# A change to a kernel

A Trainium2 kernel in raw Bass. Each change is traced through the code before it is run; then its result is given, and at the end why.

## The inputs

From the reference program:

~~~python
kernel_name = 'mk_adj_preln_d2_adj_r2_67c38e'
_drawn_inputs = setup_inputs
def setup_inputs(seed: int=0):
    np.random.seed(seed)
    _w = jnp.asarray
    def _rec_inputs():
        import jax
        import jax.numpy as jnp
        _gk = jax.random.key(seed)
        x = -0.006082 + 1.001 * jax.random.normal(jax.random.fold_in(_gk, 1), (8192, 64), jnp.float32)
        _w = (1.0 + jnp.arange(8192, dtype=jnp.float32)) ** (-0.5)
        _w = _w / _w.mean()
        _pij = jnp.clip(0.000244141 * _w[:, None] * _w[None, :], 0.0, 1.0)
        _a = jax.random.uniform(jax.random.fold_in(_gk, 2), (8192, 8192)) < _pij
        adj = _a.astype(jnp.int32)
        return (x, adj)
    x, adj = _rec_inputs()
    def _L0_gnn_setup():
        import jax, jax.numpy as jnp
        import numpy as np
        ALPHA = 0.2
        NEG_INF = -9000000000000000.0
        key = jax.random.key(seed)
        k1, k2, k3, k4 = jax.random.split(key, 4)
        N, F_IN, F_OUT = (512, 64, 64)
        h = jax.random.normal(k1, (N, F_IN), dtype=jnp.float32)
        adj = jax.random.randint(k2, (N, N), 0, 2, dtype=jnp.int32)
        lim_W = 1.414 * np.sqrt(6.0 / (F_IN + F_OUT))
        W = jax.random.uniform(k3, (F_IN, F_OUT), minval=-lim_W, maxval=lim_W, dtype=jnp.float32)
        lim_a = 1.414 * np.sqrt(6.0 / (2 * F_OUT + 1))
        a = jax.random.uniform(k4, (2 * F_OUT, 1), minval=-lim_a, maxval=lim_a, dtype=jnp.float32)
        return {'h': h, 'adj': adj, 'W': W, 'a': a}
    _L0_gnn_all = _L0_gnn_setup()
    _L0_gnn_in = {k: v for k, v in _L0_gnn_all.items() if k in ('W', 'a')}
    del _L0_gnn_all
    def _L1_gnn_setup():
        import jax, jax.numpy as jnp
        import numpy as np
        ALPHA = 0.2
        MASK_VAL = -9000000000000000.0
        key = jax.random.key(seed)
        k1, k2, k3 = jax.random.split(key, 3)
        N, D = (4096, 64)
        h = jax.random.normal(k1, (N, D), dtype=jnp.float32)
        adj = jax.random.randint(k2, (N, N), 0, 2, dtype=jnp.int32)
        a = jax.random.normal(k3, (2 * D, 1), dtype=jnp.float32) * (1.414 / np.sqrt(D))
        return {'h': h, 'adj': adj, 'a': a}
    _L1_gnn_all = _L1_gnn_setup()
    _L1_gnn_in = {k: v for k, v in _L1_gnn_all.items() if k in ('a',)}
    del _L1_gnn_all
    return {'x': x, 'adj': adj, 'L0_gnn_W': _L0_gnn_in['W'], 'L0_gnn_a': _L0_gnn_in['a'], 'L1_gnn_a': _L1_gnn_in['a']}
def setup_inputs(seed=0):
    import zlib
    import numpy as np
    out = dict(_drawn_inputs(seed))
    spreads = {}
    factors = {}
    for name, (base, spread) in spreads.items():
        noise = np.random.default_rng([zlib.crc32(name.encode()), seed]).standard_normal(out[name].shape)
        drawn = base * np.exp(spread * noise) if base else spread * noise
        out[name] = jnp.asarray(drawn.astype(out[name].dtype))
    for name, factor in factors.items():
        out[name] = (out[name] * factor).astype(out[name].dtype)
    return out
~~~

## The kernel

This version passes the check below. Parts that the changes do not touch are left out, as marked.

~~~python
import concourse.bass as bass
from concourse import mybir
from contextlib import ExitStack
F32 = mybir.dt.float32
F16 = mybir.dt.float16
I32 = mybir.dt.int32
U32 = mybir.dt.uint32
I16 = mybir.dt.int16
ALU = mybir.AluOpType
ACT = mybir.ActivationFunctionType
AX = mybir.AxisListType
P = 128
ALPHA = 0.2
EPS = 1e-5
MASKED = -9.0e15
# ... lines 16 to 20 left out
SEG = 4
# ... lines 22 to 34 left out
    return sum(c for _, c in units_of(t))
# ... lines 36 to 39 left out
    for u, (_, c) in enumerate(units_of(t)):
# ... lines 41 to 45 left out
    return sum(r for r, _ in (units_of(t)[:-1] if t == 0 else units_of(t)))
# ... lines 47 to 50 left out
def score_steps(t):
    return len(segments_of(t)) + (len(segments_of(t)) > 1)
class Tile:
    def __init__(self, t, i=0):
        def so_far(of, tiles=None, per_turn=RING):
            return sum(of(k) for k in (range(t) if tiles is None else tiles)) + i * (per_turn * of(t))
        self.static, self.t = t, i * RING + t
        self.par, self.ring = t % 2, t % RING
        self.pair = i * (RING // 2) + t // 2
        self.units, self.chunks, self.groups = units_of(t), chunks_of(t), groups_of(t)
        self.segments, self.levels = segments_of(t), levels_of(t)
        self.slots = 8 * sum(r for r, _ in self.units)
        self.chunk = so_far(chunks_of)
        self.unit = so_far(lambda k: len(units_of(k)))
        self.segment = so_far(lambda k: len(segments_of(k)))
        self.group = so_far(groups_of)
        self.group_static = sum(groups_of(k) for k in range(t))
        self.ring_chunks = so_far(chunks_of, range(t % RING, t, RING), 1)
        self.take_step = so_far(take_steps)
        self.score_step = so_far(score_steps)
    def groups_until(self, back):
        return self.group - sum(groups_of(k) for k in range(self.static - back + 1, self.static))
class Window:
    def __init__(self, s, i, tiles):
        self.s, self.i, self.tiles = s, i, tiles
    def back(self, k):
        return Tile(self.s - k, self.i) if 0 <= self.s - k < self.tiles else None
def each_step(eng, tiles, lag, step, start=0):
# ... lines 79 to 86 left out
def gat_kernel(nc, x_d, adj_d, w_d, a0_d, a1_d, out_d):
    N, D = x_d.shape
    NT = N // P
# ... lines 90 to 93 left out
    NU = sum(len(units_of(t)) for t in range(NT))
# ... lines 95 to 109 left out
    with ctx:
        def sb(name, shape, dt=F32):
            return ctx.enter_context(nc.sbuf_tensor(name, shape, dt))
        def sem(name):
            return ctx.enter_context(nc.semaphore(name))
# ... lines 115 to 129 left out
        before = sb("before", [P, P])
# ... lines 131 to 160 left out
        reach = sb("reach", [P, NU])
# ... lines 162 to 168 left out
        mask = sb("mask", [P, SEG * P])
        leaky = sb("leaky", [P, SEG * P])
        scores = [sb(f"scores{r}", [P, chunks_in(r, 1) * P]) for r in range(RING)]
        top = sb("top", [P, 8])
        shift = [sb(f"shift{b}", [P, 1]) for b in range(2)]
        den = sb("den", [P, RING])
        no_edge = sb("no_edge", [P, 2])
        rec = sb("rec", [P, 2])
# ... lines 177 to 208 left out
        consts, dve_c = sem("consts_made"), sem("dve_const_step")
        x_in, w_in, x_again = sem("x_in"), sem("w_in"), sem("x_again")
        adj_in = [sem(f"adj_in{b}") for b in range(2)]
        casts, packs, counted = sem("signs_made"), sem("halves_packed"), sem("edges_counted")
        summed, placed, edged = sem("starts_summed"), sem("places_made"), sem("edges_packed")
        indexed, firsts = sem("indices_made"), sem("firsts_copied")
        dve_t, dve_i, dve_f = sem("dve_take_step"), sem("dve_index_step"), sem("dve_fault_step")
        fault_made, fault_sum, flag_made = sem("fault_made"), sem("fault_summed"), sem("flag_made")
# ... lines 217 to 225 stand in the diff
        class Table:
            def __init__(self, n):
                def s(name):
                    return sem(f"{name}_t{n}")
                self.n, self.layer = n, {0: 0, 2: 0, 3: 1}[n]
                self.step, self.act, self.var, self.root, self.h = (
                    s("dve_step"), s("act_step"), s("var_made"), s("root_made"), s("h_made"))
                self.wT_ps, self.wT, self.wa_ps, self.wa = s("wT_ps"), s("wT"), s("wa_ps"), s("wa")
                self.hT_ps, self.hT, self.rows_ps, self.rows = s("hT_ps"), s("hT"), s("rows_ps"), s("rows")
                self.mean_ps, self.mean, self.stored = s("mean_ps"), s("mean"), s("stored")
        class Attention:
            def __init__(self, n):
                def s(name):
                    self.signals.append(sem(f"{name}_{n}"))
                    return self.signals[-1]
                self.n, self.signals = n, []
                self.index_copied, self.rows_in = s("index_copied"), [s(f"rows_in{r}") for r in range(RING)]
                self.s2T_turned, self.s2T_made, self.s2_spread = s("s2T_turned"), s("s2T_made"), s("s2_spread")
                self.slope_made, self.distance_made, self.s2_read = (
                    s("slope_made"), s("distance_made"), s("s2_read"))
                self.masked, self.dve, self.shifted, self.probs = (
                    s("masked"), s("dve_score_step"), s("shifted"), s("probs_made"))
                self.turned, self.turned_copied, self.group_summed = (
                    s("turned"), s("turned_copied"), s("group_summed"))
                self.copied = s("sums_copied")
        class Dense:
            def __init__(self, n, spare=None):
                def s(name):
                    return spare.signals.pop() if spare else sem(f"dense_{name}_{n}")
                self.n = n
                self.s2, self.adj, self.dve, self.shifted, self.probs = (
                    s("s2"), s("adj_in"), s("dve_step"), s("shifted"), s("probs"))
                self.turned, self.copied, self.summed, self.done = s("turned"), s("copied"), s("summed"), s("done")
                self.post, self.neg, self.exp, self.x_in, self.x_out = s("post"), s("neg"), s("exp"), s("x_in"), s("x_out")
        first_table, dense_tables = Table(0), [Table(2), Table(3)]
        layers = [Attention(0), Attention(1)]
# ... lines 262 to 269 stand in the diff
            def wait(self):
                self.eng.wait_ge(self.s, self.base + self.n)
                if self.gated:
# ... lines 273 to 278 stand in the diff
        def col(ap, at, n=1):
            return ap[:, bass.ds(at, n)]
        def tiles_of(ap3, t, n=1):
            return ap3[:, bass.ds(t, n), :]
        def head_of(ap):
            return ap[0:HEAD * P, :].rearrange("(t p) d -> p t d", p=P)
# ... lines 285 to 288 left out
        def rows_dma(eng, to_dram, ap_d, ap3, s):
            for part, view in ((slice(0, HEAD), head_of(ap_d)), (slice(HEAD, NT), tail_of(ap_d))):
                a, b = (view, ap3[:, part, :]) if to_dram else (ap3[:, part, :], view)
                eng.dma_start(a, b).then_inc(s, 16)
        def scores_of(tile):
            return big_scores if tile.static == 0 else scores[tile.ring][:, 0:tile.chunks * P]
# ... lines 295 to 297 left out
        def _(sp):
            def load_tile(w):
                cur = w.back(0)
                if cur:
                    if cur.static >= 2:
                        sp.wait_ge(casts, cur.t * 2 - 2)
                    src = adj_head[w.s] if w.s < HEAD else adj_tail[w.i * RING + (w.s - HEAD)]
# ... lines 305 to 311 stand in the diff
                    else:
                        dst = tail_of(table_d[1])[:, bass.ds(w.i * RING + (done.static - HEAD), 2), :]
                    sp.dma_start(dst, src).then_inc(pair_out, 16)
            def dense_loads(L, B):
                sp.wait_ge(B.rows, NT // 4)
                with nc.allow_non_contiguous_dma(reason="one column, on the dense path alone"):
# ... lines 318 to 321 left out
                for t in range(HEAD):
                    if t:
                        sp.wait_ge(L.done, t)
                    sp.dma_start(adj[0][:, :], adj_head[t]).then_inc(L.adj, 16)
                with sp.Fori(0, TAIL) as i:
                    sp.wait_ge(L.done, i + HEAD)
# ... lines 328 to 335 left out
            def step(w):
                load_tile(w)
                if w.s == 2:
                    sp.wait_ge(first_table.rows, NT // 4)
                    rows_dma(sp, True, table_d[0], table3[:, :, 0:RG], first_table.stored)
            each_step(sp, NT, 17, step)
            sp.wait_ge(pair_out, NT // 2 * 16)
            sp.wait_ge(flag_made, 1)
            dense = sp.value_load(flag[0:1, 0:1], min_val=0, max_val=1)
            with sp.If(dense < 1):
                def store(w):
                    done = w.back(3)
                    if done and w.s % RING == RING - 1:
                        sp.wait_ge(out_pairs, done.pair + 2)
                        src = x3[:, bass.ds(done.t, RING), :]
                        if done.static < HEAD:
                            dst = head_of(out_d)[:, done.static:done.static + RING, :]
# ... lines 353 to 373 left out
        def _(pool):
            G = nc.gpsimd
            def make_consts():
# ... lines 377 to 379 left out
                G.affine_select(out=identity[:, :], in_=identity[:, :], compare_op=ALU.not_equal, fill=1.0,
                                base=0, pattern=[[-1, P]], channel_multiplier=1).then_inc(consts, 1)
                G.affine_select(out=before[:, :], in_=before[:, :], compare_op=ALU.is_gt, fill=0.0,
                                base=0, pattern=[[1, P]], channel_multiplier=-1).then_inc(consts, 1)
                G.iota(word_no[:, :], [[1, WORDS]], base=-OFFSET, channel_multiplier=0,
                       allow_small_or_imprecise_dtypes=True).then_inc(consts, 1)
                G.iota(edge_no[:, :], [[1, KMAX + EMAX]], base=-KMAX, channel_multiplier=0,
# ... lines 387 to 390 left out
            def gather(L, cur):
                if cur.static >= RING:
                    pool.wait_ge(L.group_summed, cur.groups_until(RING))
                G.tensor_copy(index[cur.ring][:, 0:cur.chunks], col(index_all, cur.chunk, cur.chunks)
                              ).then_inc(L.index_copied, 1)
                pool.wait_ge(L.index_copied, cur.t + 1)
                gate(pool)
# ... lines 398 to 402 left out
            def reach_of(cur):
                n = len(cur.units)
                c = Steps(pool, pool_m, cur.t * 4, gated=True)
                count, first, half, mid, far = (
                    col(a, cur.unit, n) for a in (count_all, first_all, half_count, middle, reach))
                pool.wait_ge(firsts, cur.t + 1)
                gate(pool)
                c(G.tensor_tensor(half, count, halves[:, 0:n], ALU.mult))
                c.inc(G.tensor_tensor(far, half, quarters[:, 0:n], ALU.subtract))
                c(G.tensor_tensor(mid, halves[:, 0:n], half, ALU.subtract))
                c.inc(G.tensor_tensor(mid, mid, first, ALU.subtract))
            def sums(a):
# ... lines 415 to 421 stand in the diff
                    gate(pool)
                G.tensor_tensor(by_tile(pair_a[:, :]), acc3[:, r:r + 2, :],
                                rec[:, :].unsqueeze(2).to_broadcast(wide), ALU.mult).then_inc(pool_1, 1)
                G.tensor_tensor(by_tile(pair_b[:, :]), no_edge[:, :].unsqueeze(2).to_broadcast(wide),
                                mean_row[0][:, :].unsqueeze(1).to_broadcast(wide), ALU.mult
                                ).then_inc(pool_1, 1)
                c.n = 2
                c.wait()
                c(G.tensor_tensor(pair_a[:, :], pair_a[:, :], pair_b[:, :], ALU.add))
                G.tensor_scalar(pair_b[:, :], pair_a[:, :], 0.0, None, ALU.min).then_inc(neg_made, 1)
            def residual(a):
                c = Steps(pool, pool_2, a.pair * 3, gated=True)
                pool.wait_ge(exp_made, a.pair + 1)
                gate(pool)
                c.inc(G.tensor_scalar(pair_b[:, :], pair_b[:, :], -1.0, None, ALU.add))
                c(G.tensor_scalar(pair_a[:, :], pair_a[:, :], 0.0, None, ALU.max))
                c(G.tensor_tensor(pair_a[:, :], pair_a[:, :], pair_b[:, :], ALU.add))
                G.tensor_tensor(tiles_of(x3, a.t, 2), by_tile(pair_a[:, :]), tiles_of(x3, a.t, 2), ALU.add
                                ).then_inc(x1_made, 1)
            def normal(a):
                c = Steps(pool, pool_3, a.pair * 9, gated=True)
# ... lines 443 to 445 left out
                pool.wait_ge(root_made, a.pair + 1)
                gate(pool)
                if a.static:
                    c.wait()
                c.inc(G.tensor_tensor(by_tile(pair_h[:, :]), tiles_of(x3, a.t, 2),
                                      mean.unsqueeze(2).to_broadcast(wide), ALU.subtract))
                c.inc(G.tensor_scalar(v, var, EPS, None, ALU.add))
                c(G.tensor_tensor(z, root, root, ALU.mult))
                c(G.tensor_tensor(z, z, v, ALU.mult))
                c(G.tensor_scalar(z, z, -0.5, 1.5, ALU.mult, ALU.add))
                c(G.tensor_tensor(z, z, root, ALU.mult))
                c(G.tensor_tensor(by_tile(pair_h[:, :]), by_tile(pair_h[:, :]),
                                  z.unsqueeze(2).to_broadcast(wide), ALU.mult))
                c(G.tensor_scalar(pair_h[:, :], pair_h[:, :], 0.0, None, ALU.max))
                G.tensor_copy(table3[:, bass.ds(a.t, 2), 0:D], by_tile(pair_h[:, :])).then_inc(h_made, 1)
                c(G.tensor_tensor(h_sum[:, :], h_sum[:, :], pair_h[:, :], ALU.add))
            def step(w):
                if w.back(1):
                    reach_of(w.back(1))
                cur = w.back(2)
                if cur:
                    pool.wait_ge(indexed, cur.t + 1)
                    gather(layers[0], cur)
                if w.s % 2 and w.back(9):
                    residual(w.back(9))
                if w.s % 2 and w.back(7):
                    sums(w.back(7))
                if w.s % 2 == 0 and w.back(12):
                    normal(w.back(12))
# ... lines 475 to 482 left out
            with pool.If(dense < 1):
                pool.wait_ge(pair_out, NT // 2 * 16)
                each_step(pool, NT, RING, step2)
        @block.scalar
        def _(act):
# ... lines 488 to 516 left out
            def cast(cur, h):
                if h == 0:
                    act.wait_ge(adj_in[cur.par], cur.pair * 16 + 16)
                    if cur.static >= 2:
                        act.wait_ge(counted, cur.t - 1)
                if cur.static >= 1:
                    act.wait_ge(packs, cur.t * 2 - 1 + h)
                gate(act)
                A.activation(signs[h][:, :], adj[cur.par][:, h * HALF:(h + 1) * HALF], ACT.Sign,
                             accum_out=degree[cur.par][:, h:h + 1]).then_inc(casts, 1)
            def probs(L, t):
# ... lines 528 to 534 stand in the diff
                sc = scores_of(t)
                A.activation(sc, sc, ACT.Exp, bias=shift[t.par][:, :],
                             accum_out=den[:, t.ring:t.ring + 1]).then_inc(L.probs, 1)
            def copy_s2(L, t, k):
                n = t.segments[k][3]
                act.wait_ge(L.s2T_turned, t.segment + (k + 1))
                A.copy(s2T[0:n, :], s2T_ps[0:n, 0:P]).then_inc(L.s2T_made, 1)
            def slopes(L, t, k):
                u, c0, e0, n = t.segments[k]
                g, w = t.segment + k, n * P
                if t.static or k:
                    act.wait_ge(L.masked, g)
                act.wait_ge(L.s2_spread, g + 1)
                gate(act)
                A.activation(slope[:, 0:w], s2_ps[:, 0:w], ACT.Identity, bias=col(s1_slope[L.n], t.t),
                             scale=ALPHA).then_inc(L.slope_made, 1)
                A.activation(mask[:, 0:w], edge_no[:, KMAX + e0:KMAX + e0 + w], ACT.Abs,
                             bias=col(middle, t.unit + u)).then_inc(L.distance_made, 1)
            def copy_turned(L, t, k):
# ... lines 554 to 558 left out
                gate(act)
                A.copy(buffer[:, 0:n], turned_ps[:, 0:n]).then_inc(L.turned_copied, 1)
            def step(w):
                L = layers[0]
                cur, t3, t5 = w.back(0), w.back(3), w.back(5)
                if cur and w.s:
                    cast(cur, 0)
                    cast(cur, 1)
                if t3:
                    act.wait_ge(pool_m, t3.t * 4 + 4)
                    gate(act)
                    copy_s2(L, t3, 0)
                    slopes(L, t3, 0)
                if t5:
                    probs(L, t5)
                    copy_turned(L, t5, 0)
                if t3:
                    for k in range(1, len(t3.segments)):
                        copy_s2(L, t3, k)
                        slopes(L, t3, k)
                if t5:
                    for k in range(1, t5.groups):
                        copy_turned(L, t5, k)
                if w.s % 2 and w.back(9):
                    a = w.back(9)
                    act.wait_ge(neg_made, a.pair + 1)
                    A.activation(pair_b[:, :], pair_b[:, :], ACT.Exp).then_inc(exp_made, 1)
                if w.s % 2 == 0 and w.back(12):
                    a = w.back(12)
                    root = root2[a.ring // 2][:, :]
                    act.wait_ge(var_made, a.pair + 1)
                    if a.static >= 4:
                        act.wait_ge(pool_3, a.pair * 9 - 9)
                    gate(act)
                    A.activation(root, aggr[a.ring // 2][:, :].rearrange("p (t v) -> p t v", v=2)[:, :, 1],
                                 ACT.Ln, bias=eps[:, :]).then_inc(act_r, 1)
                    act.wait_ge(act_r, a.pair + 1)
                    A.activation(root, root, ACT.Exp, scale=-0.5).then_inc(root_made, 1)
            def step2(w):
                L = layers[1]
# ... lines 599 to 601 left out
                if t1:
                    probs(L, t1)
                if cur:
                    slopes(L, cur, 0)
                    for k in range(1, len(cur.segments)):
# ... lines 607 to 611 left out
            def dense_attend(L):
                with act.Fori(0, NT) as i:
                    act.wait_ge(L.shifted, i + 1)
                    gate(act)
                    A.activation(dense_scores, dense_scores, ACT.Exp, bias=shift[0][:, :],
                                 accum_out=den[:, 0:1]).then_inc(L.probs, 1)
# ... lines 618 to 629 left out
            make_table(B, range(NT // 8, NT // 4))
            mean(B)
            A.mul(s1_slope[0][:, :], table3[:, :, D + 1], ALPHA).then_inc(s1_made, 1)
            A.copy(s1[0][:, :], table3[:, :, D + 1]).then_inc(s1_made, 1)
            act.wait_ge(s1_made, 2)
            each_step(act, NT, 13, step)
# ... lines 636 to 642 stand in the diff
                act.wait_ge(s1_made, 3)
                each_step(act, NT, 1, step2)
            with act.If(dense > 0):
                for L, B in zip(dense_layers, dense_tables):
                    roots(B, 0, 1)
                    if L.n == 0:
# ... lines 649 to 656 left out
        def _(dve):
            V = nc.vector
            def make_consts():
                c = Steps(dve, dve_c)
                c.inc(V.memset(eps[:, :], EPS))
                c.inc(V.memset(mean_of[:, :], 1.0 / N))
                at = 0
                for t in range(HEAD):
                    for _, chunks in units_of(t):
                        c.inc(V.memset(room[:, at:at + 1], float(chunks * P)))
                        at += 1
                c.inc(V.memset(room[:, at:NU], float(TAIL_UNITS[0][1] * P)))
                dve.wait_ge(consts, 9)
                c.inc(V.tensor_copy(select[:, :].rearrange("k (c p) -> k c p", p=P),
                                    identity[0:SEG, 0:SEG].unsqueeze(2).to_broadcast((SEG, SEG, P))))
                for b in range(BITS):
                    c.inc(V.tensor_scalar(weights[:, b * P:(b + 1) * P], identity[:, :], float(1 << b),
                                          None, ALU.mult))
                c.wait()
                return c.n
            def normalise(B, k, n, src3, centred3, square3, out3):
                at, m = slice(k * (NT // n), (k + 1) * (NT // n)), NT // n
                c = Steps(dve, B.step, 12 * k)
                var, _, y, z, mean = (stat[:, j * NT:(j + 1) * NT][:, at] for j in range(5))
                wide = (P, m, D)
                src, centred, square, out = (a[:, at, :] for a in (src3, centred3, square3, out3))
                c(V.tensor_reduce(mean, src, AX.X, ALU.add))
                c(V.tensor_scalar(mean, mean, 1.0 / D, None, ALU.mult))
                c(V.tensor_tensor(centred, src, mean.unsqueeze(2).to_broadcast(wide), ALU.subtract))
                c(V.tensor_tensor(square, centred, centred, ALU.mult))
                c(V.tensor_reduce(var, square, AX.X, ALU.add))
                V.tensor_scalar(var, var, 1.0 / D, None, ALU.mult).then_inc(B.var, 1)
                dve.wait_ge(B.var, k + 1)
                c(V.tensor_scalar(mean, var, EPS, None, ALU.add))
                dve.wait_ge(B.root, k + 1)
                c(V.tensor_tensor(z, y, y, ALU.mult))
                c(V.tensor_tensor(z, z, mean, ALU.mult))
                c(V.tensor_scalar(z, z, -0.5, 1.5, ALU.mult, ALU.add))
                c(V.tensor_tensor(z, y, z, ALU.mult))
                c(V.tensor_tensor(centred, centred, z.unsqueeze(2).to_broadcast(wide), ALU.mult))
# ... lines 697 to 704 stand in the diff
                c(V.scalar_tensor_tensor(out=keys[:, :], in0=packed[cur.par][:, :], scalar=float(WORDS),
                                         in1=word_no[:, :], op0=ALU.mult, op1=ALU.add))
                src = keys
                for r in range(rounds):
                    best = found[:, 8 * r:8 * r + 8]
                    gate(dve)
                    c(V.max(best, src[:, :]))
                    if r < rounds - 1:
                        gate(dve)
# ... lines 714 to 719 left out
                c.inc(V.tensor_scalar(word_of[:, 0:n], f_i, WORDS - 1, None, ALU.bitwise_and))
# ... lines 721 to 724 left out
                for level in range(levels):
                    if cur.static == 0:
# ... lines 727 to 729 left out
                    c.inc(V.scalar_tensor_tensor(out=out.bitcast(I32), in0=b_i, scalar=EXPONENT,
# ... lines 731 to 736 left out
                c.wait()
                m = (levels - (cur.static == 0)) * n
                c(V.tensor_scalar(lower[:, 0:m], lower[:, 0:m], 0.25, None, ALU.max))
                last_rounds = cur.units[-1][0]
                at = n if cur.static == 0 else 0
                for r in range(last_rounds):
                    best = ranked[:, at + 8 * r:at + 8 * r + 8]
                    gate(dve)
                    c(V.max(best, lower[:, 0:m]))
                    if r < last_rounds - 1:
                        gate(dve)
# ... lines 748 to 751 left out
                c.inc(V.tensor_scalar(exponent[:, 0:n], r_i, 23 - (WORDS.bit_length() - 1), ((1 << 9) - 1) * WORDS,
                                      ALU.logical_shift_right, ALU.bitwise_and))
                c(V.tensor_scalar(column[:, 0:n], r_i, WORDS - 1, None, ALU.bitwise_and))
                if cur.static >= 2:
                    dve.wait_ge(edged, cur.unit - len(units_of(cur.static - 1)))
                c(V.tensor_scalar(pairs[:, :, 1], exponent[:, 0:n], 126.0 * WORDS, 0.0, ALU.subtract, ALU.max))
                k, nu = 0, len(cur.units)
                for u, (r, _) in enumerate(cur.units):
                    c.inc(V.tensor_scalar(valid[:, k:k + 8 * r], pairs[:, k:k + 8 * r, 1], 0.5, None,
                                          ALU.is_ge, ALU.add, accum_out=col(count_all, cur.unit + u)))
                    k += 8 * r
                c.wait()
                c.inc(V.tensor_tensor(pairs[:, :, 0], column[:, 0:n], valid[:, 0:n], ALU.mult))
                found_n = col(count_all, cur.unit)
                if nu > 1:
                    found_n = total[:, 0:1]
                    c(V.tensor_reduce(found_n, col(count_all, cur.unit, nu), AX.X, ALU.add))
                d = degree[cur.par]
                V.scalar_tensor_tensor(out=col(missed, cur.t), in0=d[:, 0:1], scalar=d[:, 1:2],
                                       in1=found_n, op0=ALU.add, op1=ALU.subtract).then_inc(counted, 1)
                assert c.n == take_steps(cur.static), (cur.static, c.n, take_steps(cur.static))
            def index_of(t):
                dve.wait_ge(edged, t.unit + len(t.units))
                if t.static:
                    dve.wait_ge(indexed, t.t)
# ... lines 777 to 785 stand in the diff
                V.tensor_copy(col(first_all, cur.unit, nu), starts_ps[:, 0:nu]).then_inc(firsts, 1)
                dve.wait_ge(firsts, cur.t + 1)
                for u, (r, chunks) in enumerate(cur.units):
                    if cur.static or u:
                        dve.wait_ge(edged, cur.unit + u)
                    V.tensor_scalar(place[:, 0:8 * r + chunks * P],
# ... lines 792 to 798 stand in the diff
                    dve.wait_ge(L.slope_made, g + 1)
# ... lines 800 to 884 stand in the diff
                c = Steps(dve, dve_f)
                dve.wait_ge(counted, NT)
                dve.wait_ge(firsts, NT)
                c.inc(V.tensor_reduce(fault[:, 0:1], missed[:, :], AX.X, ALU.max,
                                      apply_absolute_value=True))
                c(V.tensor_tensor(half_count[:, :], first_all[:, :], count_all[:, :], ALU.add))
                c(V.tensor_tensor(half_count[:, :], half_count[:, :], room[:, :], ALU.subtract))
                c.inc(V.tensor_reduce(fault[:, 1:2], half_count[:, :], AX.X, ALU.max))
                c(V.memset(fault[:, 3:4], 1.0))
                V.tensor_scalar(fault[:, 2:3], fault[:, 0:1], fault[:, 1:2], 0.0, ALU.max, ALU.is_gt
                                ).then_inc(fault_made, 1)
                dve.wait_ge(fault_sum, 1)
                V.tensor_scalar(flag[0:1, 0:1], edges_ps[0:1, 256:257], 0.0, None, ALU.is_gt
                                ).then_inc(flag_made, 1)
                dve.wait_ge(flag_made, 1)
            out_step = sem("dve_out_step")
# ... lines 901 to 910 stand in the diff
                                  mean_row[1][:, :].unsqueeze(1).to_broadcast(wide), ALU.mult))
                c(V.tensor_tensor(pair_a[:, :], pair_a[:, :], pair_b[:, :], ALU.add))
                x = tiles_of(x3, a.t, 2)
                V.scalar_tensor_tensor(out=x, in0=by_tile(pair_a[:, :]), scalar=0.0, in1=x, op0=ALU.max,
                                       op1=ALU.add).then_inc(out_pairs, 1)
                dve.wait_ge(out_pairs, a.pair + 1)
# ... lines 917 to 923 stand in the diff
                    dve.wait_ge(L.copied, w.back(2).t + 2)
                    finish(w.back(2))
            def dense_attend(L):
                BLK = SEG * P
                dve.wait_ge(L.s2, 48)
                per_tile = 1 + 3 * (N // BLK) + 1 + 2
                with dve.Fori(0, NT) as i:
                    c = Steps(dve, L.dve, i * per_tile)
                    dve.wait_ge(L.adj, i * 16 + 16)
                    c(V.tensor_scalar(dense_scores, adj[0][:, :], 0.0, MASKED, ALU.is_le, ALU.mult))
                    for k in range(N // BLK):
                        at = slice(k * BLK, (k + 1) * BLK)
                        c(V.tensor_scalar(slope[:, :], s2_row[:, at],
                                          table3[:, bass.ds(i, 1), D + 1], None, ALU.add))
                        c(V.scalar_tensor_tensor(out=leaky[:, :], in0=slope[:, :], scalar=ALPHA,
                                                 in1=slope[:, :], op0=ALU.mult, op1=ALU.max))
                        gate(dve)
                        c(V.tensor_tensor_reduce(
                            out=dense_scores[:, at], in0=leaky[:, :], in1=dense_scores[:, at],
                            scale=1.0, scalar=FLOOR, op0=ALU.add, op1=ALU.max,
                            accum_out=found[:, k:k + 1]))
                    c(V.tensor_reduce(top[:, 0:1], found[:, 0:N // BLK], AX.X, ALU.max))
                    V.tensor_scalar(shift[0][:, :], top[:, 0:1], -1.0, None, ALU.mult
                                    ).then_inc(L.shifted, 1)
                    for q in range(NT // 4):
                        dve.wait_ge(L.turned, i * (NT // 4) + (q + 1))
                        V.tensor_copy(probsT[0][:, :], turned_ps[:, :]).then_inc(L.copied, 1)
                    dve.wait_ge(L.summed, i + 1)
                    c.inc(V.tensor_copy(tiles_of(agg3, i), sum_ps[:, 0:D].unsqueeze(1)))
                    c.inc(V.tensor_copy(col(den_all, i), den[:, 0:1]))
                    c.wait()
                    dve.sem_inc(L.done, 1)
                    assert c.n == per_tile, c.n
            def dense_divide(L, c):
                none, r = stat[:, 0:NT], stat[:, NT:2 * NT]
                c(V.tensor_scalar(none, den_all[:, :], 0.5, None, ALU.is_lt))
                c(V.tensor_tensor(r, den_all[:, :], none, ALU.add))
                c(V.reciprocal(r, r))
                wide = (P, NT, D)
                c(V.tensor_tensor(agg3, agg3, r.unsqueeze(2).to_broadcast(wide), ALU.mult))
                c(V.tensor_tensor(by_tile(exp_b), none.unsqueeze(2).to_broadcast(wide),
                                  mean_row[L.n][:, :].unsqueeze(1).to_broadcast(wide), ALU.mult))
                c(V.tensor_tensor(agg[:, :], agg[:, :], exp_b, ALU.add))
            make_consts()
# ... lines 968 to 974 stand in the diff
            with dve.If(dense < 1):
                dve.wait_ge(h_total, 1)
                each_step(dve, NT, 2, step2)
            with dve.If(dense > 0):
                dve.wait_ge(x_again, 32)
                normalise(dense_tables[0], 0, 1, x3, by_tile(centred_b), by_tile(square_b), agg3)
                for L, B in zip(dense_layers, dense_tables):
                    dve.wait_ge(B.mean, 1)
                    dense_attend(L)
                    c = Steps(dve, L.post)
                    dense_divide(L, c)
                    if L.n == 0:
# ... lines 987 to 989 left out
                        c(V.scalar_tensor_tensor(out=agg[:, :], in0=exp_b, scalar=-1.0, in1=agg[:, :],
                                                 op0=ALU.add, op1=ALU.max))
                        c(V.tensor_tensor(agg[:, :], agg[:, :], x_b, ALU.add))
# ... lines 993 to 996 left out
                    else:
                        dve.wait_ge(L.x_in, 16)
                        V.scalar_tensor_tensor(out=agg[:, :], in0=agg[:, :], scalar=0.0, in1=x_b,
                                               op0=ALU.max, op1=ALU.add).then_inc(L.x_out, 1)
        @block.tensor
        def _(pe):
# ... lines 1003 to 1009 left out
            def make_table(B, quads, pieces):
                rhs, n = (w_sb[:, :], R) if B.layer == 0 else (a_sb[:, 2:4], 2)
                for q in quads:
                    pe.wait_ge(B.h, q * pieces // (NT // 4) + 1)
# ... lines 1014 to 1048 left out
            def pack_edges(t):
                slot, chunk = 0, 0
                for u, (r, chunks) in enumerate(t.units):
                    pe.wait_ge(placed, t.unit + (u + 1))
# ... lines 1053 to 1079 left out
            def turn_probs(L, t, k):
                if k == 0:
                    pe.wait_ge(L.probs, t.t + 1)
                if t.static or k:
                    pe.wait_ge(L.turned_copied, t.group + k)
                chunks, _ = place_of_group(t, k)
# ... lines 1086 to 1090 left out
            def sum_rows(L, t):
                for k in range(t.groups):
# ... lines 1093 to 1096 left out
                    if k == 0 and t.static:
                        pe.wait_ge(L.copied, t.t)
# ... lines 1099 to 1103 left out
            def step(w):
                L = layers[0]
                cur, t1, t3, t5 = (w.back(k) for k in (0, 1, 3, 5))
                if cur and w.s:
                    words_of(cur, 0)
                if t1:
                    starts(t1)
                if cur and w.s:
                    words_of(cur, 1)
                if t3:
                    turn_s2(L, t3, 0)
                    spread_s2(L, t3, 0)
                if t5:
                    turn_probs(L, t5, 0)
                if t1:
                    pack_edges(t1)
                if t3:
                    for k in range(1, len(t3.segments)):
                        turn_s2(L, t3, k)
                        spread_s2(L, t3, k)
                if t5:
                    sum_rows(L, t5)
# ... lines 1126 to 1143 left out
            def dense_attend(L):
                with pe.Fori(0, NT) as i:
                    pe.wait_ge(L.probs, i + 1)
                    for q in range(NT // 4):
# ... lines 1148 to 1151 left out
                        pe.wait_ge(L.copied, i * (NT // 4) + (q + 1))
# ... lines 1153 to 1204 left out
~~~

## The check

Each version is built for the chip and then run in the instruction-level simulator with its race detector on. The run must end, and the outputs must be finite and agree with the reference within bounds. A version can fail by a data race, a semaphore race, a deadlock, NaN or inf, wrong values, a read of memory that it has not written, or a refusal by the build. The simulator fills memory that was never written with NaN and refuses most reads of bytes that still belong to an earlier tile.

## Change 1, to the kernel above

~~~diff
--- before.py
+++ after.py
@@ -217,9 +217,9 @@
         gates = sem("gate")
         recs, den_used, neg_made, exp_made = sem("recs_made"), sem("sums_used"), sem("neg_made"), sem("exp_made")
         x1_made, var_made, root_made, h_made = sem("x1_made"), sem("var_made"), sem("root_made"), sem("h_made")
-        row_made, pair_out = sem("pair_rows_made"), sem("pair_rows_stored")
+        pair_out = sem("pair_rows_stored")
         pool_1, pool_2, pool_3 = sem("pool_sum_step"), sem("pool_x_step"), sem("pool_h_step")
-        dve_r, dve_v, dve_d, act_r = sem("dve_rec_step"), sem("dve_var_step"), sem("dve_dot_step"), sem("act_root_step")
+        dve_v, dots_made, act_r = sem("dve_var_step"), sem("dots_made"), sem("act_root_step")
         h_mean, h_total, s1_made, out_pairs, out_in = (sem("h_mean_summed"), sem("h_mean_made"), sem("s1_slope_made"),
                                                        sem("out_pairs_made"), sem("out_stored"))
         pool_m = sem("reach_made")
@@ -262,8 +262,9 @@
         dense_layers = [Dense(0, layers[1]), Dense(1)]
         block = ctx.enter_context(nc.Block())
         class Steps:
-            def __init__(self, eng, s, base=0, gated=False):
+            def __init__(self, eng, s, base=0, gated=False, between=None):
                 self.eng, self.s, self.base, self.n, self.gated = eng, s, base, 0, gated
+                self.between = between
             def inc(self, ins):
                 self.n += 1
                 ins.then_inc(self.s, 1)
@@ -273,6 +274,8 @@
                     gate(self.eng)
             def __call__(self, ins):
                 self.inc(ins)
+                if self.between:
+                    next(self.between, None)
                 self.wait()
         def gate(eng):
             eng.sem_inc(gates, 1)
@@ -305,7 +308,7 @@
                     sp.dma_start(adj[cur.par][:, :], src).then_inc(adj_in[cur.par], 16)
                 done = w.back(17)
                 if done and w.s % 2:
-                    sp.wait_ge(row_made, done.pair + 1)
+                    sp.wait_ge(dots_made, done.pair * 4 + 4)
                     src = table3[:, bass.ds(done.t, 2), 0:RG]
                     if done.static < HEAD:
                         dst = head_of(table_d[1])[:, done.static:done.static + 2, :]
@@ -415,7 +418,8 @@
                 c = Steps(pool, pool_1, a.pair * 3, gated=True)
                 wide = (P, 2, D)
                 r = a.ring
-                pool.wait_ge(recs, a.pair + 1)
+                pool.wait_ge(layers[0].copied, a.t + 2)
+                pool.wait_ge(recs, a.pair * 3 + 3)
                 gate(pool)
                 if a.static >= 2:
                     pool.wait_ge(x1_made, a.pair)
@@ -528,7 +532,7 @@
                 act.wait_ge(L.shifted, t.t + 1)
                 if t.static >= RING:
                     if L.n == 0:
-                        act.wait_ge(recs, t.pair - 1)
+                        act.wait_ge(recs, t.pair * 3 - 3)
                     else:
                         act.wait_ge(out_pairs, t.pair - 1)
                 gate(act)
@@ -636,7 +640,7 @@
             act.wait_ge(flag_made, 1)
             dense = act.value_load(flag[0:1, 0:1], min_val=0, max_val=1)
             with act.If(dense < 1):
-                act.wait_ge(row_made, NT // 2)
+                act.wait_ge(dots_made, NT // 2 * 4)
                 A.mul(s1_slope[1][:, :], s1[1][:, :], ALPHA).then_inc(s1_made, 1)
                 act.wait_ge(h_mean, 1)
                 A.copy(mean_row[1][:, :], sum_ps[:, 0:D]).then_inc(h_total, 1)
@@ -697,8 +701,8 @@
                 c(V.tensor_scalar(out, centred, 0.0, None, ALU.max))
                 assert c.n == 12
                 dve.sem_inc(B.h, 1)
-            def take(cur):
-                c = Steps(dve, dve_t, cur.take_step)
+            def take(cur, between):
+                c = Steps(dve, dve_t, cur.take_step, between=between)
                 rounds = word_rounds_of(cur.static)
                 n, levels = 8 * rounds, cur.levels
                 dve.wait_ge(packs, cur.t * 2 + 2)
@@ -777,9 +781,11 @@
                 n = t.chunks
                 e = edges_ps[:, 0:2 * n].rearrange("p (c v) -> p c v", v=2)
                 V.tensor_reduce(edge_f[:, 0:n], e, AX.X, ALU.add).then_inc(dve_i, 1)
+                yield
                 dve.wait_ge(dve_i, t.t + 1)
                 V.tensor_scalar(col(index_all, t.chunk, n), edge_f[:, 0:n], float(-WORDS), 0.0, ALU.add,
                                 ALU.max).then_inc(indexed, 1)
+                yield
             def place_of(cur):
                 nu = len(cur.units)
                 dve.wait_ge(summed, cur.t + 1)
@@ -792,7 +798,6 @@
                                     edge_no[:, KMAX - 8 * r:KMAX + chunks * P],
                                     col(first_all, cur.unit + u), None, ALU.is_equal).then_inc(placed, 1)
             def score(L, cur):
-                c = Steps(dve, L.dve, cur.score_step)
                 sc = scores_of(cur)
                 for k, (u, c0, e0, n) in enumerate(cur.segments):
                     g, w = cur.segment + k, n * P
@@ -800,85 +805,103 @@
                     V.scalar_tensor_tensor(out=leaky[:, 0:w], in0=s2_ps[:, 0:w], scalar=col(s1[L.n], cur.t),
                                            in1=slope[:, 0:w], op0=ALU.add, op1=ALU.max
                                            ).then_inc(L.s2_read, 1)
+                    yield
                     dve.wait_ge(L.distance_made, g + 1)
-                    c.inc(V.tensor_scalar(mask[:, 0:w], mask[:, 0:w], col(reach, cur.unit + u), MASKED,
-                                          ALU.is_gt, ALU.mult))
+                    V.tensor_scalar(mask[:, 0:w], mask[:, 0:w], col(reach, cur.unit + u), MASKED,
+                                    ALU.is_gt, ALU.mult).then_inc(L.dve, 1)
+                    yield
                     if k == 0 and cur.static >= RING:
                         dve.wait_ge(L.turned, cur.groups_until(RING))
+                    if k == 0 and cur.static:
+                        dve.wait_ge(L.shifted, cur.t)
                     dve.wait_ge(L.s2_read, g + 1)
-                    c.wait()
+                    dve.wait_ge(L.dve, cur.score_step + (k + 1))
                     gate(dve)
                     V.tensor_tensor_reduce(
                         out=sc[:, c0 * P:c0 * P + w], in0=leaky[:, 0:w], in1=mask[:, 0:w], scale=1.0,
                         scalar=FLOOR, op0=ALU.add, op1=ALU.max, accum_out=top[:, k:k + 1]
                     ).then_inc(L.masked, 1)
+                    yield
                     dve.wait_ge(L.masked, g + 1)
                 m = top[:, 0:1]
                 if len(cur.segments) > 1:
                     m = top[:, 7:8]
-                    c(V.tensor_reduce(m, top[:, 0:len(cur.segments)], AX.X, ALU.max))
+                    V.tensor_reduce(m, top[:, 0:len(cur.segments)], AX.X, ALU.max).then_inc(L.dve, 1)
+                    yield
+                    dve.wait_ge(L.dve, cur.score_step + score_steps(cur.static))
                 if cur.static >= 2:
                     dve.wait_ge(L.probs, cur.t - 1)
                 V.tensor_scalar(shift[cur.par][:, :], m, -1.0, None, ALU.mult).then_inc(L.shifted, 1)
-                dve.wait_ge(L.shifted, cur.t + 1)
-                assert c.n == score_steps(cur.static) - 0, (cur.static, c.n)
+                yield
             def copy_sum(L, t):
                 dve.wait_ge(L.group_summed, t.group + t.groups)
                 if L.n == 0 and t.static >= RING:
                     dve.wait_ge(neg_made, t.pair - 1)
                 V.tensor_copy(acc3[:, t.ring:t.ring + 1, :], sum_ps[:, 0:D].unsqueeze(1)
                               ).then_inc(L.copied, 1)
-            def reciprocals(a, s, pairs_done):
+            def reciprocals(a, s, base):
                 d = den[:, a.ring:a.ring + 2]
-                c = Steps(dve, s, pairs_done * 2)
-                c(V.tensor_scalar(no_edge[:, :], d, 0.5, None, ALU.is_lt))
-                c(V.tensor_tensor(rec[:, :], d, no_edge[:, :], ALU.add))
+                V.tensor_scalar(no_edge[:, :], d, 0.5, None, ALU.is_lt).then_inc(s, 1)
+                yield
+                dve.wait_ge(s, base + 1)
+                V.tensor_tensor(rec[:, :], d, no_edge[:, :], ALU.add).then_inc(s, 1)
+                yield
+                dve.wait_ge(s, base + 2)
+                V.reciprocal(rec[:, :], rec[:, :]).then_inc(s, 1)
+                yield
             def variance(a):
                 dve.wait_ge(x1_made, a.pair + 1)
                 if a.static >= 4:
                     dve.wait_ge(pool_3, a.pair * 9 - 9)
+                if a.static:
+                    dve.wait_ge(var_made, a.pair)
+                gate(dve)
                 for k in range(2):
                     V.bn_stats(stats[:, 6 * k:6 * k + 6], x3[:, bass.ds(a.t + k, 1), :]).then_inc(dve_v, 1)
+                yield
                 dve.wait_ge(dve_v, a.pair * 3 + 2)
                 gate(dve)
                 V.bn_aggr(aggr[a.ring // 2][:, 0:2], stats[:, 0:6]).then_inc(dve_v, 1)
                 V.bn_aggr(aggr[a.ring // 2][:, 2:4], stats[:, 6:12]).then_inc(var_made, 1)
-                dve.wait_ge(var_made, a.pair + 1)
+                yield
             def dot(a):
                 dve.wait_ge(h_made, a.pair + 1)
                 for k in range(2):
                     for j, out in enumerate((s1[1][:, bass.ds(a.t + k, 1)],
                                              table3[:, bass.ds(a.t + k, 1), D])):
-                        ins = V.scalar_tensor_tensor(
+                        n = 2 * k + j
+                        if a.static or n:
+                            dve.wait_ge(dots_made, a.pair * 4 + n)
+                        V.scalar_tensor_tensor(
                             out=dots[:, :].unsqueeze(1), in0=table3[:, bass.ds(a.t + k, 1), 0:D], scalar=1.0,
                             in1=a_row[:, j * D:(j + 1) * D].unsqueeze(1), op0=ALU.mult, op1=ALU.mult,
-                            accum_out=out)
-                        if (k, j) == (1, 1):
-                            ins.then_inc(row_made, 1)
-                            dve.wait_ge(row_made, a.pair + 1)
-                        else:
-                            ins.then_inc(dve_d, 1)
-                            dve.wait_ge(dve_d, a.pair * 3 + (2 * k + j + 1))
-            def step(w):
+                            accum_out=out).then_inc(dots_made, 1)
+                        yield
+            def others(w):
                 L = layers[0]
-                if w.back(0):
-                    take(w.back(0))
                 if w.back(3):
-                    score(L, w.back(3))
+                    if w.s == 3:
+                        dve.wait_ge(s1_made, 2)
+                    yield from score(L, w.back(3))
                 if w.back(1):
-                    index_of(w.back(1))
-                if w.back(5):
-                    copy_sum(L, w.back(5))
+                    yield from index_of(w.back(1))
                 if w.s % 2 == 0 and w.back(6):
                     a = w.back(6)
                     if a.static >= 2:
                         dve.wait_ge(neg_made, a.pair)
-                    reciprocals(a, dve_r, a.pair)
-                    V.reciprocal(rec[:, :], rec[:, :]).then_inc(recs, 1)
+                    yield from reciprocals(a, recs, a.pair * 3)
                 if w.s % 2 == 0 and w.back(10):
-                    variance(w.back(10))
+                    yield from variance(w.back(10))
                 if w.s % 2 and w.back(13):
-                    dot(w.back(13))
+                    yield from dot(w.back(13))
+                if w.back(5):
+                    copy_sum(L, w.back(5))
+            def step(w):
+                pieces = others(w)
+                if w.back(0):
+                    take(w.back(0), pieces)
+                for _ in pieces:
+                    pass
                 if w.back(0):
                     place_of(w.back(0))
             def judge():
@@ -901,10 +924,10 @@
             def finish(a):
                 wide = (P, 2, D)
                 c = Steps(dve, out_step, a.pair * 6)
-                c.wait() if a.static else None
-                reciprocals(a, out_step, a.pair * 3)
-                c.n = 2
-                c(V.reciprocal(rec[:, :], rec[:, :]))
+                for _ in reciprocals(a, out_step, a.pair * 6):
+                    pass
+                c.n = 3
+                c.wait()
                 c.inc(V.tensor_tensor(by_tile(pair_a[:, :]), acc3[:, a.ring:a.ring + 2, :],
                                       rec[:, :].unsqueeze(2).to_broadcast(wide), ALU.mult))
                 c(V.tensor_tensor(by_tile(pair_b[:, :]), no_edge[:, :].unsqueeze(2).to_broadcast(wide),
@@ -917,7 +940,8 @@
             def step2(w):
                 L = layers[1]
                 if w.back(0):
-                    score(L, w.back(0))
+                    for _ in score(L, w.back(0)):
+                        pass
                 if w.back(1):
                     copy_sum(L, w.back(1))
                 if w.s % 2 == 0 and w.back(2):
@@ -968,7 +992,6 @@
             dve.wait_ge(x_in, 32)
             for k in range(PIECES):
                 normalise(first_table, k, PIECES, x3, agg3, table3[:, :, 0:D], agg3)
-            dve.wait_ge(s1_made, 2)
             each_step(dve, NT, 13, step)
             judge()
             dense = dve.value_load(flag[0:1, 0:1], min_val=0, max_val=1)
~~~

### Trace

1. The diff, hunk by hunk.
- Semaphores: `row_made` and `dve_r`, `dve_d` go; `dots_made` comes. `recs` stays.
- `Steps` takes `between`; `__call__` advances that generator between increment and wait.
- SP: the pair store waits `dots_made >= pair*4+4`.
- Pool `sums`: new wait `layers[0].copied >= a.t+2`; `recs >= pair*3+3`.
- Scalar `probs`: `recs >= pair*3-3`. Scalar tail: `dots_made >= NT//2*4`.
- `take(cur, between)`; `index_of`, `score`, `reciprocals`, `variance`, `dot` become generators with yields. `score` drops its `Steps`, adds a `shifted` wait, and loses its last one.
- `reciprocals` includes the third instruction and takes `base`; `variance` gains a `var_made` wait and loses the one at its end.
- `step`: `others` runs score, index, reciprocals, variance, dot, then `copy_sum`, spread through `take`.
- `finish` and `step2` drain the generators; the `s1_made` wait moves to step 3.

2. Counts of the renamed semaphores. `reciprocals` increments `recs` three times per pair with base `a.pair*3`. Pair 0 reaches 3, pair 15 reaches 48, pair 31 reaches 96. Pool waits 3, 48, 96. `dots_made` goes up four times per pair; pair 0 ends at 4, pair 31 at 128, and SP and Scalar wait 4..128 and 128. The inner wait `a.pair*4 + n` for n = 0..3 makes each dot wait for the one before, which also orders the shared `dots` buffer. These counts close.

3. `den` write after read. Scalar `probs` of tile t writes `den[:, t.ring]` and waits `recs >= t.pair*3 - 3`. For tile 4 that is 3: pair 0 has all three instructions done, both reads of `den` included. For tile 63 it is 90, pairs 0..29; pair 29 is tiles 58 and 59, the former owner of ring slot 3. Closed.

4. Does `take` interleaved with `score` form a cycle? At step s, `take(s)` first waits `packs`, so the PE has passed `words_of(s, 1)`. The next piece waits `slope_made` of tile s-3, which Scalar issues after `cast(s, 0/1)`; those need `packs` and `counted >= s-1`, from take s-2. Later segments need PE `pack_edges(s-1)`, fed by `placed` of step s-1. `probs >= s-4` needs Scalar `probs(s-5)`, fed by `shifted` of step s-2. No piece waits for the unfinished part of `take(s)` in these lines. Closed on the printed lines.

5. `score` pieces. `leaky` is written, then `mask`, then both are read after `s2_read >= g+1` and `dve >= score_step+k+1`. `score_steps` is one per segment plus one for the reduction, and the last wait uses the full count. `top` is overwritten by the next tile: `if k == 0 and cur.static: dve.wait_ge(L.shifted, cur.t)` covers the read by the shift instruction. `leaky` of the next segment follows the wait on `masked >= g+1`. Closed.

6. `index_of`, `variance`, `dot`. `index_of` waits `indexed >= t.t` before reusing `edge_f`. `variance` waits `var_made >= a.pair` before rewriting `stats`; `dve_v >= pair*3+2` counts the earlier `bn_aggr` of each pair. `dot` reads a pair after `h_made >= a.pair+1`. Closed.

7. `finish`. Base `a.pair*6`, three increments in `reciprocals`, `c.n = 3`, then three more: six. Pair 0 ends at 6, pair 1 starts at base 6. The removed leading wait covered the previous pair's `no_edge` and `rec` reads, and those are waited inside that `finish` and through `out_pairs`. In `step2` its den reads follow `copied >= back(2).t+2`. Closed.

8. `copy_sum` now comes after `reciprocals`. Pool `sums` reads `acc3[:, r:r+2]`; formerly `recs` implied both copies. The new wait `copied >= a.t+2` supplies that. Closed for `acc3`.

9. The same move also affects `den`. `reciprocals(a)` with a = s-6 reads `d = den[:, a.ring:a.ring + 2]`, that is tiles s-6 and s-5. Tile s-5 gets its `den` column from Scalar `probs(L, t5)` of the very same step s. Before, `copy_sum(L, w.back(5))` ran first and waited `group_summed >= t.group + t.groups`; the PE sums tile s-5 only after `pe.wait_ge(L.probs, t.t + 1)`. That chain now stands after the read. What else orders it?

10. Ordinary trip. `score(L, w.back(3))` comes first in `others` and contains `dve.wait_ge(L.probs, cur.t - 1)` with cur = s-3, so `probs >= s-4`: tiles 0..s-5 are finished. At s = 6: `probs >= 2`, tiles 0 and 1, exactly what pair 0 reads. At s = 30: `probs >= 26`, tiles up to 25, and the read is of 24 and 25. At s = 66: back(3) is tile 63, `probs >= 62`, and the read is of 60 and 61. Closed for all these.

11. Last trip. N = 8192 gives NT = 64. `each_step(dve, NT, 13, step)` runs on into the draining steps, since `back(k)` returns `None` once `s-k >= tiles`. At s = 68: `back(0)`, `back(1)` and `back(3)` (tile 65) are `None`; `back(6)` is tile 62, so pair 31 is read: den columns of tiles 62 and 63, ring slots 2 and 3. No `score` runs at steps 67 or 68. The last `probs` wait by Vector was 62, at s = 66. `copy_sum(62)` at s = 67 covers tile 62. Tile 63's `probs` is issued by Scalar at its own step 68.

12. Does some other wait cover tile 63? The only one in front of the read is `dve.wait_ge(neg_made, a.pair)`, 31: Pool's `sums` of pair 30, at Pool step 67. Before it Pool does `residual(58)`, waiting `exp_made >= 30`, issued by Scalar late in step 67. That is before `probs(63)` in Scalar's program, so it orders nothing about it. `dot` at s = 67 waits `h_made >= 28`, pair 27, older still. `gate` is only `eng.sem_inc(gates, 1)`, with no wait. `copy_sum(63)`, whose `group_summed` wait would cover it, is the last item of step 68's `others`. Vector and Scalar are separate engines; the Trainium skill's architecture page says they run in parallel and synchronise only through semaphores.

13. So `V.tensor_scalar(no_edge, d, 0.5, ...)` and `V.tensor_tensor(rec, d, no_edge, ...)` of pair 31 read den slot 3 with nothing ordering them against the Scalar `accum_out=den[:, 3:4]` of tile 63. In the other direction, `probs(63)` waits `shifted >= 64` and `recs >= 90` only, both met before pair 31 starts. If Vector wins, it reads tile 59's sum. Steps per loop are in left-out lines of `each_step`, but the drain must process pair 31 somewhere, and there tile 65 does not exist.

14. Weighing. Counts, queue order and buffer reuse close elsewhere. The missing ordering at the drain is a property of the waits and present on every schedule; wrong values are only a possible consequence. The forecast is a data race on `den` between Vector and Scalar in the last pair of the first layer.

Verdict before the run: it fails with a data race (chance of passing: 6 in 100).

### Result

The version failed with a data race.

~~~text
RaceCondition: Single-core race (core 0)
READ(den) without proper synchronization with prior op WRITE(den) which is Activation instruction #624, but this READ is only synchronized with Activation instructions through #623.
Prior Instruction I-3599 : ACT Activation out=[dt.float32@scores3_set:[[768, 128], [1, 256]], dt.float32@den_set+3:[[4, 128], [1, 1]]] in=[dt.float32@scores3_set:[[768, 128], [1, 256]], dt.float32@shift1_set:[[1, 128], [1, 1]], 1, 0] func=ActivationFunctionType.Exp  update:S[probs_made_0]++1
Current Instruction I-7718 : DVE TensorScalarPtr wait:S[neg_made]>=31 out=[dt.float32@no_edge_set:[[2, 128], [1, 2]]] in=[dt.float32@den_set+2:[[4, 128], [1, 2]], 0.5] op0=AluOpType.is_lt reverse0=False op1=AluOpType.bypass reverse1=False apply_transpose=False is_tensor_scalar_addr=False is_scalar_tensor_tensor=False is_tensor_tensor_scan=False negate_second_output=False  update:S[recs_made]++1
~~~

## Trying a fix

Steps 11 to 13 of the trace found this. Activation #624, I-3599, writes `den_set+3` for tile 63; I-7718 reads from `den_set+2` for pair 31, behind `neg_made` >= 31 alone. The move of `copy_sum` took the ordering away; a direct `probs` wait restores it and leaves the move alone.

~~~diff
--- before.py
+++ after.py
@@ -890,4 +890,5 @@
                     if a.static >= 2:
                         dve.wait_ge(neg_made, a.pair)
+                    dve.wait_ge(L.probs, a.t + 2)
                     yield from reciprocals(a, recs, a.pair * 3)
                 if w.s % 2 == 0 and w.back(10):
~~~

For pair 31 the wait asks for 64, which Scalar's `probs(63)` supplies; it needs `shifted` at 64 and `recs` at 90, both from earlier Vector steps, so no cycle shows. In ordinary trips the value is s-4, which `score` already awaits. `finish` reads `den` behind `copied` and needs nothing. What remains is a second race at the drain or between layers that this stop hid; the waits traced there hold, so passing is likely. Chance of passing: 86 in 100.

The patched version passed the check.

The run confirms that the added wait closes the race and that no second fault showed in the simulator; the patched version was not run on a chip. The patch cures the fault. Through step 66 it asks for no more than `score` has waited for; at step 68 Vector waits for tile 63's Exp before pair 31's reciprocals. Putting `copy_sum` back before them would also order the column, but would undo that move.

## Why change 1 failed

The rule is that engines run in parallel and synchronise only through semaphores, as the Trainium skill's architecture page states. Before the change, `copy_sum` stood in front of the read, and its `group_summed` wait led back through the PE to `L.probs`. A chip would be exposed too: if Vector ran first, it would read tile 59's sum and compute a wrong reciprocal.

The trace in hindsight. The forecast was right. Steps 9 to 12 decided it, and they hold: the lost chain, its substitute in `score`, and the absence of both in the drain. Step 13 relied on the left-out body of `each_step` for the drain; the failing result settles that doubt. Step 4, the freedom from deadlock, rested on printed lines only. The patched version keeps the same interleaving and ends, which settles it for the simulator.

To carry over. When a copy is moved after a reader, list every buffer that its waits or its own place in the queue ordered: here `den` through its waits, and `acc3` through its place before the `recs` increments. Then test the remaining waits in every step, the draining steps included, where the stage that supplied them may no longer run.
